# A change to a kernel

A Trainium2 kernel in Tile for eight cores. Each change is traced through the code before it is run; then its result is given, and at the end why.

## The reference

~~~python
import numpy as np
import jax
import jax.numpy as jnp
def _softmax(x, axis=-1):
    return jax.nn.softmax(x, axis=axis)
def _gelu(x):
    return jax.nn.gelu(x, approximate=True)
def _silu(x):
    return jax.nn.silu(x)
def _sigmoid(x):
    return jax.nn.sigmoid(x)
def _layernorm(x, axis=-1, eps=1e-05):
    m = jnp.mean(x, axis=axis, keepdims=True)
    v = jnp.var(x, axis=axis, keepdims=True)
    return (x - m) / jnp.sqrt(v + eps)
def _scatter_add(tgt, idx, src, axis=0):
    return tgt.at[idx].add(src)
def _segment_sum(src, seg, n):
    return jax.ops.segment_sum(src, seg, n)
kernel_name = 'mk_seq_postln_d1_jaxref_r2_00dda2'
def setup_float32(seed: int=0):
    np.random.seed(seed)
    _w = jnp.asarray
    def _L0_attn_setup():
        import jax, jax.numpy as jnp
        import numpy as np
        HEADS = 16
        NUM_LANDMARKS = 64
        PINV_ITERS = 6
        D_MODEL = 512
        def _moore_penrose_pinv(x, num_iters):
            m = x.shape[-1]
            I = jnp.eye(m, dtype=x.dtype)
            V = x
            for _ in range(num_iters):
                KV = x @ V
                V = 0.25 * V @ (13.0 * I - KV @ (15.0 * I - KV @ (7.0 * I - KV)))
            return V
        key = jax.random.key(0)
        k1, k2, k3 = jax.random.split(key, 3)
        b, n, d = (4, 2048, D_MODEL)
        hidden_states = jax.random.normal(k1, (b, n, d), dtype=jnp.float32)
        Wqkv = jax.random.normal(k2, (d, 3 * d), dtype=jnp.float32) * 0.02
        bqkv = jnp.zeros((3 * d,), dtype=jnp.float32)
        Wout = jax.random.normal(k3, (d, d), dtype=jnp.float32) * 0.02
        bout = jnp.zeros((d,), dtype=jnp.float32)
        return {'hidden_states': hidden_states, 'Wqkv': Wqkv, 'bqkv': bqkv, 'Wout': Wout, 'bout': bout}
    _L0_attn_in = _L0_attn_setup()
    def _L0_ffn_setup():
        import jax, jax.numpy as jnp
        import numpy as np
        INT8_MAX = 127.0
        def _absmax_scale(x, axes):
            amax = jnp.max(jnp.abs(x), axis=axes, keepdims=True)
            return jnp.maximum(amax, 1e-12) / INT8_MAX
        key = jax.random.key(0)
        k1, k2 = jax.random.split(key)
        lhs = jax.random.normal(k1, (4, 4096, 512), dtype=jnp.float32)
        rhs = jax.random.normal(k2, (512, 512), dtype=jnp.float32)
        return {'lhs': lhs, 'rhs': rhs}
    _L0_ffn_in = _L0_ffn_setup()
    _d = {'L0_attn_hidden_states': _L0_attn_in['hidden_states'], 'L0_attn_Wqkv': _L0_attn_in['Wqkv'], 'L0_attn_bqkv': _L0_attn_in['bqkv'], 'L0_attn_Wout': _L0_attn_in['Wout'], 'L0_attn_bout': _L0_attn_in['bout'], 'L0_ffn_rhs': _L0_ffn_in['rhs']}
    _x0 = _d['L0_attn_hidden_states']
    _d['L0_attn_hidden_states'] = jax.random.normal(jax.random.fold_in(jax.random.key(0), 1), (8, 2048, 512), dtype=_x0.dtype)
    del _x0
    return _d
def reference_float32(L0_attn_hidden_states, L0_attn_Wqkv, L0_attn_bqkv, L0_attn_Wout, L0_attn_bout, L0_ffn_rhs):
    def _L0_attn_ref(hidden_states, Wqkv, bqkv, Wout, bout):
        import jax, jax.numpy as jnp
        import numpy as np
        HEADS = 16
        NUM_LANDMARKS = 64
        PINV_ITERS = 6
        D_MODEL = 512
        def _moore_penrose_pinv(x, num_iters):
            m = x.shape[-1]
            I = jnp.eye(m, dtype=x.dtype)
            V = x
            for _ in range(num_iters):
                KV = x @ V
                V = 0.25 * V @ (13.0 * I - KV @ (15.0 * I - KV @ (7.0 * I - KV)))
            return V
        b, n, d = hidden_states.shape
        h, m = (HEADS, NUM_LANDMARKS)
        dh = d // h
        scale = 1.0 / np.sqrt(dh).astype(np.float32)
        l = n // m
        qkv = hidden_states @ Wqkv + bqkv
        q, k, v = jnp.split(qkv, 3, axis=-1)
        def to_heads(t):
            return t.reshape(b, n, h, dh).transpose(0, 2, 1, 3)
        q, k, v = (to_heads(q), to_heads(k), to_heads(v))
        q = q * scale
        q_l = q.reshape(b, h, m, l, dh).mean(axis=3)
        k_l = k.reshape(b, h, m, l, dh).mean(axis=3)
        sim1 = jnp.einsum('bhid,bhjd->bhij', q, k_l)
        sim2 = jnp.einsum('bhid,bhjd->bhij', q_l, k_l)
        sim3 = jnp.einsum('bhid,bhjd->bhij', q_l, k)
        attn1 = jax.nn.softmax(sim1, axis=-1)
        attn2 = jax.nn.softmax(sim2, axis=-1)
        attn3 = jax.nn.softmax(sim3, axis=-1)
        attn2_inv = _moore_penrose_pinv(attn2, PINV_ITERS)
        out = attn1 @ (attn2_inv @ (attn3 @ v))
        out = out.transpose(0, 2, 1, 3).reshape(b, n, d)
        out = out @ Wout + bout
        return out
    def _L0_ffn_ref(lhs, rhs):
        import jax, jax.numpy as jnp
        import numpy as np
        INT8_MAX = 127.0
        def _absmax_scale(x, axes):
            amax = jnp.max(jnp.abs(x), axis=axes, keepdims=True)
            return jnp.maximum(amax, 1e-12) / INT8_MAX
        lhs_scale = _absmax_scale(lhs, (2,))
        rhs_scale = _absmax_scale(rhs, (0,))
        q_lhs = jnp.clip(jnp.round(lhs / lhs_scale), -INT8_MAX, INT8_MAX).astype(jnp.int8)
        q_rhs = jnp.clip(jnp.round(rhs / rhs_scale), -INT8_MAX, INT8_MAX).astype(jnp.int8)
        acc = jax.lax.dot_general(q_lhs, q_rhs, (((2,), (0,)), ((), ())), preferred_element_type=jnp.int32)
        return acc.astype(jnp.float32) * lhs_scale * rhs_scale
    x = L0_attn_hidden_states
    x = _layernorm(x + _L0_attn_ref(x, L0_attn_Wqkv, L0_attn_bqkv, L0_attn_Wout, L0_attn_bout), axis=-1)
    x = _layernorm(x + _L0_ffn_ref(x, L0_ffn_rhs), axis=-1)
    return x
_drawn_inputs = setup_float32
def setup_float32(seed=0):
    import zlib
    import numpy as np
    out = dict(_drawn_inputs(seed))
    spreads = {'L0_attn_bqkv': (0.0, 0.1), 'L0_attn_bout': (0.0, 0.278)}
    factors = {'L0_attn_Wqkv': 6.864}
    for name, (base, spread) in spreads.items():
        noise = np.random.default_rng([zlib.crc32(name.encode()), seed]).standard_normal(out[name].shape)
        drawn = base * np.exp(spread * noise) if base else spread * noise
        out[name] = jnp.asarray(drawn.astype(out[name].dtype))
    for name, factor in factors.items():
        out[name] = (out[name] * factor).astype(out[name].dtype)
    return out
def setup_inputs():
    return {k: jnp.asarray(v).astype(jnp.bfloat16) for k, v in setup_float32(0).items()}
def reference(**inputs):
    out = reference_float32(**{k: v.astype(jnp.float32) for k, v in inputs.items()})
    return jax.tree.map(lambda v: v.astype(jnp.bfloat16), out)
~~~

## The kernel

This version passes the check below.

~~~python
import numpy as np
import concourse.bass as bass
import concourse.tile as tile
from concourse import mybir
from concourse.libnrt import (
    PhysicalAddress,
    get_dma_mask_from_physical,
    logical_to_physical_core_id,
)
F32 = mybir.dt.float32
BF = mybir.dt.bfloat16
I32 = mybir.dt.int32
F16 = mybir.dt.float16
ALU = mybir.AluOpType
ACTF = mybir.ActivationFunctionType
AX = mybir.AxisListType
D = 512
NT = 16
NG = 4
H = 16
EPS = 1e-5
SCALE = float(1.0 / np.sqrt(np.float32(32.0)))
MAGIC = 12582912.0
CHUNKS = [2] * 4 + [1] * 8
NS = 16
R_MIN, R_MAX = 1e-30, 1e25
C_MIN, C_MAX = 1e-3, 3e4
FLOOR = 1e-12 * float(np.sqrt(EPS))
PERIOD = 4.427
SLOT = {
    "S0": 65.930,
    "S1": 67.589,
    "E0": 67.499,
    "E1": 69.505,
    "A0": 70.286,
    "A1": 71.407,
    "N0": 71.897,
    "N1": 72.597,
    "TA": 74.833,
    "OT": 75.637,
    "Y": 78.397,
    "B1": 79.971,
    "XN": 81.011,
    "AM": 82.320,
    "SR": 83.500,
    "Q": 85.009,
    "T6": 87.952,
    "TQ": 82.974,
    "QE": 83.920,
    "U": 86.361,
    "B2": 87.718,
    "L2": 89.104,
    "X2": 89.241,
    "SB": 89.260,
    "F": 90.311,
}
SECOND = ("TQ", "QE", "U", "B2", "L2", "X2", "SB", "F")
BACK = [2.885, 2.481, 2.981, 2.873, 2.516, 3.435, 3.638, 3.749, 4.041, 4.32, 4.071, 4.868, 5.413, 4.895, 5.546, 4.936]
FRONT = [-0.47, 0.329, -0.149, 0.515, 0.475, 0.136, 0.695, 0.454, 0.93, 1.022, 1.51, 1.571, 2.096, 2.355, 2.539, 2.407]
ORDER = [
    (t, n)
    for _, t, n in sorted(
        (t * PERIOD + c + (BACK[t] if n in SECOND else FRONT[t]), t, n) for t in range(NT) for n, c in SLOT.items()
    )
]
def input_shard_spec():
    return {"L0_attn_hidden_states": (("core_a", "core_b", "hbm"), None, None)}
def _consts():
    c = np.zeros((128, 128 + 64 + 4), np.float32)
    c[:, :128] = np.eye(128)
    c[:64, 128:192] = np.eye(64)
    c[64:, 128:192] = np.eye(64)
    for j in range(4):
        c[32 * j : 32 * j + 32, 192 + j] = 1.0 / 32
    return c
def kernel(tc, ins, outs):
    nc = tc.nc
    out = outs[0]
    table = nc.inline_tensor(_consts(), name="ctab")
    mine = nc.dram_tensor("mine", [2048, D], BF)
    landing_safe = nc.dram_tensor("landing_safe", [8, 2048, D], BF)
    with tc.sbuf_pool(name="per", bufs=1) as per:
        P = {}
        def keep(name, shape, dt):
            if name not in P:
                P[name] = per.tile(shape, dt, name=name)
            return P[name]
        nc.scalar.preload_act_table_set("natural_log_exp_and_others")
        nidh = per.tile([128, 128], F16, name="nidh")
        ones_b = per.tile([128, 1], BF, name="ones_b")
        m1536 = per.tile([128, 1], F32, name="m1536")
        nc.gpsimd.memset(ones_b[:], 1.0)
        nc.gpsimd.memset(m1536[:], -1536.0)
        ctab = per.tile([128, 196], F32, name="ctab_sb")
        nc.sync.dma_start(ctab[:], table[:])
        st_i = ctab[:, 128:192]
        idb = per.tile([128, 128], BF, name="idb")
        idh = per.tile([128, 128], F16, name="idh")
        pool_m = per.tile([128, 4], BF, name="pool_m")
        nc.vector.tensor_copy(idb[:], ctab[:, 0:128])
        nc.vector.tensor_copy(pool_m[:], ctab[:, 192:196])
        nc.vector.tensor_copy(idh[:], ctab[:, 0:128])
        nc.vector.tensor_scalar(nidh[:], ctab[:, 0:128], -1.0, None, op0=ALU.mult)
        flags = per.tile([1, 8, 1], I32, name="flags")
        unsafe = per.tile([1, 1], I32, name="unsafe")
        cx = Layer(tc, ins, out, keep, idb, idh, pool_m, st_i, nidh, m1536)
        cx.phase_a(safe=False)
        with (
            tc.sbuf_pool(name="land", bufs=1, reuse_waits="tile") as lp,
            tc.sbuf_pool(name="wb", bufs=3, reuse_waits="tile") as wk,
            tc.psum_pool(name="psB", bufs=1, reuse_waits="tile") as ps,
        ):
            land = [lp.tile([128, 7, n, D], BF, name="land%d" % i) for i, n in enumerate(CHUNKS)]
            nsem = len(CHUNKS)
            with tc.collective(replica_groups=[list(range(8))], shared_outs=[l_[:] for l_ in land] + [flags[:]], sems=nsem + 1) as cc:
                def store(ci, t0, n, ot):
                    dst = lambda r: out[r, 128 * t0 : 128 * (t0 + n), :].rearrange("(j p) d -> p j d", p=128)
                    for arm in tc.SwitchCoreId([mybir.EngineType.Pool, mybir.EngineType.SP], n=512):
                        r = arm.logical % 8
                        if r == 0:
                            nc.sync.dma_start(dst(0), ot[:])
                            cc.wait_entry_barrier(synchronizes=[land[ci][:]])
                            tot = 0
                            for s in range(1, 8):
                                ps_ = logical_to_physical_core_id(arm.logical + s, arm.node_id_4, trn_type="TRN2")
                                tot += bin(get_dma_mask_from_physical(ps_, arm.pa.phys)).count("1")
                            cc.wait_inc(cc.sems[ci], tot, acquire=[land[ci][:]])
                            for j in range(n):
                                nc.sync.dma_start(
                                    out[1:8, 128 * (t0 + j) : 128 * (t0 + j + 1), :].rearrange("s p d -> p s d"), land[ci][:, :, j, :]
                                )
                        else:
                            dphys = logical_to_physical_core_id(arm.logical - r, arm.node_id_4, trn_type="TRN2")
                            pa = PhysicalAddress.from_phys(dphys, node_id=arm.node_id_4)
                            cc.remote_dma(
                                land[ci][:, r - 1], ot[:], remote_sem=cc.sems[ci], pid=pa.pnc, routing_id=pa.rid,
                                dma_engine_mask=get_dma_mask_from_physical(arm.pa.phys, dphys),
                            )
                def check(psum_tile):
                    rall = P["rall"]
                    amx = P["amx"]
                    ext = wk.tile([128, 8], F32, name="ext", bufs=1)
                    bad = wk.tile([128, 1], BF, name="bad", bufs=1)
                    flag = wk.tile([1, 1], I32, name="flag", bufs=1)
                    for k, (src, lo, hi) in enumerate(((rall, R_MIN, R_MAX), (amx, C_MIN, C_MAX))):
                        e = ext[:, 4 * k : 4 * k + 4]
                        nc.vector.tensor_reduce(e[:, 0:1], src[:], axis=AX.X, op=ALU.min)
                        nc.vector.tensor_reduce(e[:, 1:2], src[:], axis=AX.X, op=ALU.max)
                        nc.vector.tensor_scalar(e[:, 2:3], e[:, 0:1], lo, None, op0=ALU.is_lt)
                        nc.vector.tensor_scalar(e[:, 3:4], e[:, 1:2], hi, None, op0=ALU.is_gt)
                        nc.vector.tensor_tensor(e[:, 0:1], e[:, 2:3], e[:, 3:4], op=ALU.add)
                    nc.vector.tensor_tensor(bad[:], ext[:, 0:1], ext[:, 4:5], op=ALU.add)
                    pf = psum_tile()
                    nc.tensor.matmul(pf, lhsT=bad[:], rhs=ones_b[:], start=True, stop=True, skip_group_check=True)
                    nc.vector.tensor_copy(flag[:], pf)
                    cc.remote_dma_broadcast_einops(flags[:], flag[:], remote_sem=cc.sems[nsem], repeat="R p f -> S p R f")
                def verdict():
                    cc.wait_inc(cc.sems[nsem], 16, acquire=[flags[:]])
                    nc.vector.tensor_reduce(unsafe[:], flags[:].rearrange("p r f -> p (r f)"), axis=AX.X, op=ALU.max)
                cx.phase_b(wk, ps, False, CHUNKS, store, check)
                verdict()
        again = nc.values_load(unsafe[0:1, 0:1], skip_runtime_bounds_check_because="compared with zero only")
        with tc.If(again > 0):
            cx.phase_a(safe=True)
            with tc.sbuf_pool(name="wc", bufs=3) as wk, tc.psum_pool(name="psC", bufs=1) as ps:
                def hold(ci, t0, n, ot):
                    nc.sync.dma_start(mine[128 * t0 : 128 * (t0 + n), :].rearrange("(j p) d -> p j d", p=128), ot[:])
                cx.phase_b(wk, ps, True, CHUNKS, hold, None)
            with tc.collective(replica_groups=[list(range(8))], shared_outs=[landing_safe[:]], sems=1) as cs:
                cs.remote_dma_broadcast_einops(landing_safe[:], mine[:], remote_sem=cs.sems[0], repeat="R t d -> S R t d")
                cs.wait_inc(cs.sems[0], 16, acquire=[landing_safe[:]])
            nc.sync.dma_start(out[:, :, :], landing_safe[:])
class Layer:
    def __init__(self, tc, ins, out, keep, idb, idh, pool_m, st_i, nidh, m1536):
        self.tc, self.nc, self.ins, self.out, self.keep = tc, tc.nc, ins, out, keep
        self.idb, self.idh, self.pool_m, self.st_i, self.nidh, self.m1536 = idb, idh, pool_m, st_i, nidh, m1536
    def phase_a(self, safe):
        tc = self.tc
        tag = "s" if safe else "f"
        with (
            tc.sbuf_pool(name="pa" + tag, bufs=1) as pa,
            tc.sbuf_pool(name="wa" + tag, bufs=3) as wk,
            tc.psum_pool(name="psA" + tag, bufs=1) as psA,
        ):
            self._phase_a(safe, pa, wk, psA)
    def _phase_a(self, safe, pa, wk, psA):
        nc, keep, idb, idh, pool_m, st_i = self.nc, self.keep, self.idb, self.idh, self.pool_m, self.st_i
        ins = self.ins
        x_in = ins["L0_attn_hidden_states"]
        wqkv, bqkv = ins["L0_attn_Wqkv"], ins["L0_attn_bqkv"]
        wout, bout, rhs_in = ins["L0_attn_Wout"], ins["L0_attn_bout"], ins["L0_ffn_rhs"]
        def pP(shape, dt=F32):
            return psA.tile(shape, dt, name="pp", tag="pp", bufs=2)
        def pV(shape, dt=F32):
            return psA.tile(shape, dt, name="pv", tag="pv", bufs=2)
        x_nat = keep("x_nat", [128, NT, D], BF)
        xv = x_in[0].rearrange("(t p) d -> p t d", p=128)
        w_sb = pa.tile([128, 4, 3 * D], BF, name="w_sb")
        wv_ = wqkv[:].rearrange("(c p) n -> p c n", p=128)
        for i in range(8):
            nc.sync.dma_start(x_nat[:, 2 * i : 2 * i + 2, :], xv[:, 2 * i : 2 * i + 2, :])
        nc.sync.dma_start(w_sb[:, :, D : 2 * D], wv_[:, :, D : 2 * D])
        nc.sync.dma_start(w_sb[:, :, 0:D], wv_[:, :, 0:D])
        nc.sync.dma_start(w_sb[:, :, 2 * D :], wv_[:, :, 2 * D :])
        bias_bf = pa.tile([128, 12], BF, name="bias_bf")
        bv_bf = pa.tile([128, D], BF, name="bv_bf")
        bo_bf = pa.tile([128, D], BF, name="bo_bf")
        with nc.allow_non_contiguous_dma(reason="small bias load"):
            nc.gpsimd.dma_start(bias_bf[:], bqkv[:].rearrange("(c p) -> p c", p=128))
        nc.gpsimd.dma_start(bv_bf[:], bqkv[2 * D : 3 * D].partition_broadcast(128))
        nc.gpsimd.dma_start(bo_bf[:], bout[:].partition_broadcast(128))
        wo_sb = keep("wo_sb", [128, 4, D], BF)
        r_sb = pa.tile([128, 4, D], BF, name="r_sb")
        nc.sync.dma_start(r_sb[:], rhs_in[:].rearrange("(c p) n -> p c n", p=128))
        nc.sync.dma_start(wo_sb[:], wout[:].rearrange("(c p) n -> p c n", p=128))
        biasf = pa.tile([128, 12], F32, name="biasf")
        nc.vector.tensor_copy(biasf[:], bias_bf[:])
        QL = pa.tile([128, 4, 256], F16, name="QL")
        KL = keep("KL", [128, 4, 256], F16)
        nc.gpsimd.memset(QL[:], 0.0)
        nc.gpsimd.memset(KL[:], 0.0)
        BX = pa.tile([128, 8, 128], F16, name="BX")
        BVT = pa.tile([128, 8, 128], F16, name="BVT")
        BAT = pa.tile([128, 8, 128], F16, name="BAT")
        BT5 = pa.tile([128, 8, 128], F16, name="BT5")
        for b_ in (BX, BVT, BAT, BT5):
            nc.gpsimd.memset(b_[:], 0.0)
        M2 = keep("M2", [128, 8, 66], BF)
        nc.gpsimd.memset(M2[:], 0.0)
        nc.gpsimd.memset(M2[0:64, :, 64:65], 1.0)
        nc.gpsimd.memset(M2[64:128, :, 65:66], 1.0)
        v_ext = pa.tile([128, NT, 8, 65], BF, name="v_ext")
        nc.gpsimd.memset(v_ext[:, :, :, 64:65], 1.0)
        rall = keep("rall", [128, NT * NS + 8], F32)
        keep("amx", [128, NT], F32)
        xT = pa.tile([128, 4, 2048], BF, name="xT")
        xbT = pa.tile([128, 4, 64], F16, name="xbT")
        pb = pV([128, 4, 64])
        for t2 in range(NT // 2):
            pt = pP([128, 4, 256], BF)
            for j in range(2):
                t = 2 * t2 + j
                for c in range(4):
                    nc.tensor.transpose(pt[:, c, j * 128 : j * 128 + 128], x_nat[:, t, c * 128 : c * 128 + 128], idb[:])
                for c in range(4):
                    nc.tensor.matmul(
                        pb[:, c, 4 * t : 4 * t + 4], lhsT=x_nat[:, t, c * 128 : c * 128 + 128], rhs=pool_m[:],
                        start=True, stop=True, skip_group_check=True,
                    )
            if t2 % 2 == 0:
                nc.vector.tensor_copy(xT[:, :, t2 * 256 : t2 * 256 + 256], pt[:])
            else:
                nc.scalar.copy(xT[:, :, t2 * 256 : t2 * 256 + 256], pt[:])
        nc.vector.tensor_copy(xbT[:], pb[:])
        klT = pa.tile([128, 4, 64], F16, name="klT")
        for which, BDt in ((0, QL), (1, KL)):
            pl = pV([128, 4, 64])
            for dc in range(4):
                for c in range(4):
                    nc.tensor.matmul(
                        pl[:, dc, :], lhsT=w_sb[:, c, which * D + dc * 128 : which * D + dc * 128 + 128],
                        rhs=xbT[:, c, :], start=(c == 0), stop=(c == 3), skip_group_check=True,
                    )
            tmp = klT if which == 1 else wk.tile([128, 4, 64], F16, name="ltmp", bufs=1)
            nc.vector.tensor_tensor(
                tmp[:], pl[:], biasf[:, 4 * which : 4 * which + 4].unsqueeze(2).to_broadcast([128, 4, 64]), op=ALU.add
            )
            for r in range(4):
                nc.vector.tensor_copy(BDt[32 * r : 32 * r + 32, :, 64 * r : 64 * r + 64], tmp[32 * r : 32 * r + 32, :, :])
        SX = pa.tile([128, 8, 64], F16, name="SX")
        SVT = pa.tile([128, 8, 64], F16, name="SVT")
        p2 = pV([128, 8, 64])
        for pr in range(8):
            dc, hh = pr // 2, pr % 2
            nc.tensor.matmul(p2[:, pr, :], lhsT=QL[:, dc, hh * 128 : hh * 128 + 128], rhs=klT[:, dc, :],
                             start=True, stop=True, skip_group_check=True)
        mx2 = pa.tile([128, 8], F32, name="mx2")
        e2 = pa.tile([128, 8, 64], F32, name="e2")
        s2 = pa.tile([128, 8], F32, name="s2")
        nc.vector.tensor_reduce(mx2[:], p2[:], axis=AX.X, op=ALU.max)
        nc.vector.tensor_tensor(e2[:], p2[:], mx2[:].unsqueeze(2).to_broadcast([128, 8, 64]), op=ALU.subtract)
        nc.scalar.activation(e2[:], e2[:], ACTF.Exp, scale=SCALE)
        nc.vector.tensor_reduce(s2[:], e2[:], axis=AX.X, op=ALU.add)
        nc.vector.reciprocal(s2[:], s2[:])
        nc.vector.tensor_tensor(SX[:], e2[:], s2[:].unsqueeze(2).to_broadcast([128, 8, 64]), op=ALU.mult)
        halves = [(z, slice(64 * z, 64 * z + 64)) for z in (0, 1)]
        for z, sl in halves:
            nc.vector.tensor_copy(BX[sl, :, 64 * z : 64 * z + 64], SX[sl])
        pX = pV([128, 8, 128], F16)
        for pr in range(8):
            nc.tensor.transpose(pX[:, pr, :], BX[:, pr, :], idh[:])
        nc.vector.tensor_copy(BVT[:], pX[:])
        for z, sl in halves:
            nc.vector.tensor_copy(SVT[sl], pX[sl, :, 64 * z : 64 * z + 64])
        def bdmm(lhs, rhs):
            p = pV([128, 8, 64])
            for pr in range(8):
                nc.tensor.matmul(p[:, pr, :], lhsT=lhs[:, pr, :], rhs=rhs[:, pr, :], start=True, stop=True, skip_group_check=True)
            return p
        def ident_times(val, name):
            tl = pa.tile([128, 64], F16, name=name)
            nc.vector.tensor_scalar(tl[:], st_i, val, None, op0=ALU.mult)
            return tl
        i7, i15, i13 = ident_times(7.0, "i7"), ident_times(15.0, "i15"), ident_times(13.0, "i13")
        bc8 = lambda a: a.unsqueeze(1).to_broadcast([a.shape[0], 8, 64])
        S3 = pa.tile([128, 8, 64], F16, name="S3")
        S7 = pa.tile([128, 8, 64], F16, name="S7")
        for it in range(6):
            pAT = bdmm(BX, SVT)
            pA = bdmm(BVT, SX)
            nc.vector.tensor_tensor(S7[:], bc8(i7[:]), pA[:], op=ALU.subtract)
            for z, sl in halves:
                nc.scalar.copy(BAT[sl, :, 64 * z : 64 * z + 64], pAT[sl])
            pT2 = bdmm(BAT, S7)
            nc.vector.tensor_tensor(S3[:], bc8(i15[:]), pT2[:], op=ALU.subtract)
            pT4 = bdmm(BAT, S3)
            for z, sl in halves:
                nc.vector.tensor_tensor(BT5[sl, :, 64 * z : 64 * z + 64], bc8(i13[sl]), pT4[sl], op=ALU.subtract)
            pW = bdmm(BT5, SVT)
            if it < 5:
                nc.scalar.mul(SVT[:], pW[:], 0.25)
            for z, sl in halves:
                nc.vector.tensor_scalar(BVT[sl, :, 64 * z : 64 * z + 64], pW[sl], 0.25, None, op0=ALU.mult)
        kT = pa.tile([128, 4, 2048], BF, name="kT")
        qT = keep("qT", [128, 4, 2048], BF)
        wdq = keep("wdq", [128, 4, D], BF)
        rT = pa.tile([128, 4, D], BF, name="rT")
        ram = pa.tile([128, 4], F32, name="ram")
        rsc = pa.tile([128, 4], F32, name="rsc")
        rinv = pa.tile([128, 4], F32, name="rinv")
        def quant_in():
            for nn in range(4):
                pt = pP([128, 4, 128], BF)
                for c in range(4):
                    nc.tensor.transpose(pt[:, c, :], r_sb[:, c, nn * 128 : nn * 128 + 128], idb[:])
                nc.vector.tensor_copy(rT[:, nn, :], pt[:].rearrange("p a b -> p (a b)"))
                nc.vector.tensor_reduce(ram[:, nn : nn + 1], rT[:, nn, :], axis=AX.X, op=ALU.max, apply_absolute_value=True)
            nc.vector.tensor_scalar(rsc[:], ram[:], 1e-12, 1.0 / 127.0, op0=ALU.max, op1=ALU.mult)
            nc.vector.reciprocal(rinv[:], rsc[:])
            nc.vector.tensor_scalar(rsc[:], rsc[:], -1.0, None, op0=ALU.mult)
            for nn in range(4):
                rq = wk.tile([128, D], F32, name="rq", bufs=2)
                nc.vector.tensor_scalar(rq[:], rT[:, nn, :], rinv[:, nn : nn + 1], MAGIC, op0=ALU.mult, op1=ALU.add)
                nc.vector.tensor_scalar(rT[:, nn, :], rq[:], MAGIC, rsc[:, nn : nn + 1], op0=ALU.subtract, op1=ALU.mult)
        def quant_out():
            for c in range(4):
                pt = pP([128, 4, 128], BF)
                for nn in range(4):
                    nc.tensor.transpose(pt[:, nn, :], rT[:, nn, c * 128 : c * 128 + 128], idb[:])
                nc.vector.tensor_copy(wdq[:, c, :], pt[:].rearrange("p a b -> p (a b)"))
        def proj_T(dst, base, g):
            for dc in range(4):
                p = pP([128, 512])
                for c in range(4):
                    nc.tensor.matmul(p[:], lhsT=w_sb[:, c, base + dc * 128 : base + dc * 128 + 128],
                                     rhs=xT[:, c, g * 512 : g * 512 + 512], start=(c == 0), stop=(c == 3))
                bcol = biasf[:, base // 128 + dc : base // 128 + dc + 1]
                nc.scalar.activation(dst[:, dc, g * 512 : g * 512 + 512], p[:], ACTF.Identity, bias=bcol, scale=1.0)
        def proj_v(t):
            p = pP([128, 512])
            for c in range(4):
                nc.tensor.matmul(p[:], lhsT=xT[:, c, t * 128 : t * 128 + 128], rhs=w_sb[:, c, 2 * D : 3 * D],
                                 start=(c == 0), stop=(c == 3))
            nc.vector.tensor_copy(v_ext[:, t, :, 0:64], p[:].rearrange("p (a b) -> p a b", a=8))
        pU = [psA.tile([128, 4, 65], F32, name="pu%d" % i) for i in range(2)]
        def accumulate(pr, lhsT, t):
            nc.tensor.matmul(pU[pr // 4][:, pr % 4, :], lhsT=lhsT, rhs=v_ext[:, t, pr, :],
                             start=(t == 0 and pr % 4 == 0), stop=(t == NT - 1), skip_group_check=True)
        def attn3(t):
            e3 = wk.tile([128, 8, 128], BF, name="e3")
            for hf in range(2):
                ps = psA.tile([128, 4, 128], F32, name="ss", tag="ss", bufs=2)
                for k in range(2):
                    nc.tensor.matmul(ps[:, 2 * k : 2 * k + 2, :], lhsT=kT[:, 2 * hf + k, t * 128 : t * 128 + 128],
                                     rhs=QL[:, 2 * hf + k, :], start=True, stop=True, skip_group_check=True)
                nc.scalar.activation(e3[:, 4 * hf : 4 * hf + 4, :], ps[:], ACTF.Exp, scale=SCALE)
            for pr in range(8):
                accumulate(pr, e3[:, pr, :], t)
        def attn3_shifted(pr):
            dc, hh = pr // 2, pr % 2
            m3 = wk.tile([128, 4], F32, name="m3")
            m3s = wk.tile([128, 1], F32, name="m3s")
            sims = wk.tile([128, 4, 512], F32, name="sims", bufs=1)
            for g in range(NG):
                ps = psA.tile([128, 512], F32, name="ss", tag="ss", bufs=2)
                nc.tensor.matmul(ps[:], lhsT=QL[:, dc, hh * 128 : hh * 128 + 128], rhs=kT[:, dc, g * 512 : g * 512 + 512],
                                 start=True, stop=True)
                nc.vector.tensor_reduce(m3[:, g : g + 1], ps[:], axis=AX.X, op=ALU.max)
                nc.vector.tensor_copy(sims[:, g, :], ps[:])
            nc.vector.tensor_reduce(m3s[:], m3[:], axis=AX.X, op=ALU.max)
            nc.vector.tensor_scalar(m3s[:], m3s[:], -SCALE, None, op0=ALU.mult)
            e3n = wk.tile([128, 2048], BF, name="e3n", bufs=1)
            nc.scalar.activation(e3n[:], sims[:].rearrange("p a b -> p (a b)"), ACTF.Exp, bias=m3s[:], scale=SCALE)
            for t in range(NT):
                ptr = pP([128, 128], BF)
                nc.tensor.transpose(ptr[:], e3n[:, 128 * t : 128 * t + 128], idb[:])
                e3T = wk.tile([128, 128], BF, name="e3T")
                nc.vector.tensor_copy(e3T[:], ptr[:])
                accumulate(pr, e3T[:], t)
        for g in range(NG):
            proj_T(kT, D, g)
            for t in range(4 * g, 4 * g + 4):
                proj_v(t)
            if g == 1:
                quant_in()
            if g == 2:
                quant_out()
            if not safe:
                for t in range(4 * g, 4 * g + 4):
                    attn3(t)
            proj_T(qT, 0, g)
            nc.gpsimd.tensor_tensor(x_nat[:, 4 * g : 4 * g + 4, :], x_nat[:, 4 * g : 4 * g + 4, :],
                                    bo_bf[:].unsqueeze(1).to_broadcast([128, 4, D]), op=ALU.add)
        if safe:
            for pr in range(8):
                attn3_shifted(pr)
        rU = rall[:, NT * NS :]
        U = pa.tile([128, 8, 64], F16, name="U")
        for hb in range(2):
            nc.vector.reciprocal(rU[:, 4 * hb : 4 * hb + 4], pU[hb][:, :, 64])
            nc.vector.tensor_tensor(U[:, 4 * hb : 4 * hb + 4, :], pU[hb][:, :, 0:64],
                                    rU[:, 4 * hb : 4 * hb + 4].unsqueeze(2).to_broadcast([128, 4, 64]), op=ALU.mult)
        nc.vector.tensor_tensor(U[:], U[:], bv_bf[:].rearrange("p (a b) -> p a b", a=8), op=ALU.add)
        pM = bdmm(BVT, U)
        for z, sl in halves:
            nc.vector.tensor_copy(M2[sl, :, 32 * z : 32 * z + 32], pM[sl, :, 32 * z : 32 * z + 32])
    def phase_b(self, wk, psB, safe, chunks, store, check):
        nc, keep, idb, idh = self.nc, self.keep, self.idb, self.idh
        m1536 = self.m1536
        x_b, qT, wo_sb, wdq = keep("x_nat", None, None), keep("qT", None, None), keep("wo_sb", None, None), keep("wdq", None, None)
        KL, M2, rall, amx = keep("KL", None, None), keep("M2", None, None), keep("rall", None, None), keep("amx", None, None)
        nidh = self.nidh
        def pB(tag, shape, bufs, dt=F32):
            return psB.tile(shape, dt, name=tag, tag=tag, bufs=bufs)
        e1s, ons, onTs, xns, q16s, t16s, ams, us, mv2s, qTts, ots = ({} for _ in range(11))
        place = {}
        t0 = 0
        for ci, n in enumerate(chunks):
            for j in range(n):
                place[t0 + j] = (ci, t0, n, j)
            t0 += n
        trb = pB("tr", [128, 2, 512], 1, F16)
        P = {}
        def tr_half(h, dt):
            v = trb[:, h, :]
            return (v if dt == F16 else v.bitcast(dt)).rearrange("p (a b) -> p a b", a=4)
        def scores(t, hf):
            if t not in e1s:
                e1s[t] = wk.tile([128, 8, 128], BF, name="e1", bufs=4)
            tok = slice(128 * t, 128 * t + 128)
            if safe:
                ps = pB("sim", [128, 8, 64], 2)
                for k in range(2):
                    nc.tensor.matmul(ps[:, 4 * k : 4 * k + 4, :], lhsT=qT[:, 2 * hf + k, tok], rhs=KL[:, 2 * hf + k, :],
                                     start=True, stop=True, skip_group_check=True)
                m1 = wk.tile([128, 8], F32, name="m1")
                d1 = wk.tile([128, 8, 64], F32, name="d1", bufs=2)
                e1n = wk.tile([128, 8, 64], BF, name="e1n", bufs=2)
                nc.vector.tensor_reduce(m1[:], ps[:], axis=AX.X, op=ALU.max)
                nc.vector.tensor_tensor(d1[:], ps[:], m1[:].unsqueeze(2).to_broadcast([128, 8, 64]), op=ALU.subtract)
                nc.scalar.activation(e1n[:], d1[:], ACTF.Exp, scale=SCALE)
                pt = tr_half(0, BF)
                for k in range(4):
                    nc.tensor.transpose(pt[:, k, :], e1n[:, 2 * k : 2 * k + 2, :].rearrange("p a b -> p (a b)"), idb[:])
                nc.vector.tensor_copy(e1s[t][:, 4 * hf : 4 * hf + 4, :], pt)
                return
            ps = pB("sim", [128, 4, 128], 2)
            for k in range(4):
                pr = 4 * hf + k
                nc.tensor.matmul(ps[:, k, :], lhsT=KL[:, pr // 2, 128 * (pr % 2) : 128 * (pr % 2) + 128],
                                 rhs=qT[:, pr // 2, tok], start=True, stop=True, skip_group_check=True)
            P[t, "sim", hf] = ps
        def exps(t, hf):
            if not safe:
                nc.scalar.activation(e1s[t][:, 4 * hf : 4 * hf + 4, :], P[t, "sim", hf][:], ACTF.Exp, scale=SCALE)
        def attn(t, hf):
            if t not in ons:
                ons[t] = wk.tile([128, 8, 2, 32], BF, name="on")
            po = P[t, "po", hf] = pB("po", [128, 4, 66], 2)
            for k in range(4):
                nc.tensor.matmul(po[:, k, :], lhsT=e1s[t][:, 4 * hf + k, :], rhs=M2[:, 4 * hf + k, :],
                                 start=True, stop=True, skip_group_check=True)
        def norm(t, hf):
            po = P[t, "po", hf]
            r = rall[:, NS * t + 8 * hf : NS * t + 8 * hf + 8].rearrange("p (q h) -> p q h", q=4)
            nc.vector.reciprocal(r, po[:, :, 64:66])
            nc.vector.tensor_tensor(ons[t][:, 4 * hf : 4 * hf + 4], po[:, :, 0:64].rearrange("p q (h e) -> p q h e", h=2),
                                    r.unsqueeze(3).to_broadcast([128, 4, 2, 32]), op=ALU.mult)
        def attn_T(t):
            pt = P[t, "tr"] = tr_half(0, BF)
            flat = ons[t][:].rearrange("p q h e -> p (q h e)")
            for c in range(4):
                nc.tensor.transpose(pt[:, c, :], flat[:, c * 128 : c * 128 + 128], idb[:])
        def attn_T_out(t):
            onTs[t] = wk.tile([128, 4, 128], BF, name="onT")
            nc.scalar.copy(onTs[t][:], P[t, "tr"])
        def stats(p, t, name):
            mv = P[t, name] = wk.tile([128, 2], F32, name=name, bufs=4)
            st = wk.tile([128, 6], F32, name="st")
            nc.vector.bn_stats(st[:], p[:])
            nc.vector.bn_aggr(mv[:], st[:])
        def out_proj(t):
            py = P[t, "y"] = pB("yu", [128, D], 3)
            nc.tensor.matmul(py[:], lhsT=idb[:], rhs=x_b[:, t, :], start=True, stop=False)
            for k in range(4):
                nc.tensor.matmul(py[:], lhsT=onTs[t][:, k, :], rhs=wo_sb[:, k, :], start=False, stop=(k == 3))
        def centre(t):
            xns[t] = wk.tile([128, D], F32 if safe else F16, name="xn", bufs=4)
            nc.scalar.activation(xns[t][:], P[t, "y"][:], ACTF.Identity, bias=P[t, "mv"][:, 0:1], scale=-1.0)
        def absmax(t):
            nc.vector.tensor_reduce(amx[:, t : t + 1], xns[t][:], axis=AX.X, op=ALU.max, apply_absolute_value=True)
        def scales(t):
            am = ams[t] = wk.tile([128, 4], F32, name="am", bufs=6)
            nc.vector.tensor_scalar(am[:, 0:1], amx[:, t : t + 1], FLOOR, 1.0 / 127.0, op0=ALU.max, op1=ALU.mult)
            nc.vector.reciprocal(am[:, 2:3], am[:, 0:1])
        def quantise(t):
            q16s[t] = wk.tile([128, D], F16, name="q16", bufs=4)
            nc.vector.tensor_scalar(q16s[t][:], xns[t][:], ams[t][:, 2:3], 1536.0, op0=ALU.mult, op1=ALU.add)
        def residual(t):
            am = ams[t]
            t16s[t] = wk.tile([128, D], F16, name="t16", bufs=4)
            nc.gpsimd.tensor_scalar(t16s[t][:], xns[t][:], am[:, 2:3], 1.0, op0=ALU.mult, op1=ALU.mult)
            nc.gpsimd.tensor_scalar(am[:, 1:2], P[t, "mv"][:, 1:2], EPS, EPS, op0=ALU.add, op1=ALU.mult)
            nc.gpsimd.tensor_tensor(am[:, 3:4], am[:, 2:3], am[:, 2:3], op=ALU.mult)
            nc.gpsimd.tensor_tensor(am[:, 3:4], am[:, 3:4], am[:, 1:2], op=ALU.mult)
        def quant_T(t):
            pt = P[t, "tq"] = tr_half(1, F16)
            for c in range(4):
                nc.tensor.transpose(pt[:, c, :], q16s[t][:, c * 128 : c * 128 + 128], idh[:])
        def quant_T_out(t):
            qTts[t] = wk.tile([128, 4, 128], BF, name="qTt")
            if t % 2:
                nc.vector.tensor_scalar(qTts[t][:], P[t, "tq"], -1536.0, None, op0=ALU.add)
            else:
                nc.scalar.activation(qTts[t][:], P[t, "tq"], ACTF.Identity, bias=m1536[:], scale=1.0)
        def ffn(t):
            pu = P[t, "u"] = pB("yu", [128, D], 3)
            for k in range(4):
                nc.tensor.matmul(pu[:], lhsT=qTts[t][:, k, :], rhs=wdq[:, k, :], start=(k == 0), stop=False)
            nc.tensor.matmul(pu[:], lhsT=nidh[:], rhs=t16s[t][:], start=False, stop=True)
        def ln2_log(t):
            r2 = P[t, "r2"] = wk.tile([128, 4], F32, name="r2")
            nc.scalar.activation(r2[:, 2:3], P[t, "mv2"][:, 1:2], ACTF.Ln, bias=ams[t][:, 3:4], scale=1.0)
        def ln2_exp(t):
            nc.scalar.activation(P[t, "r2"][:, 3:4], P[t, "r2"][:, 2:3], ACTF.Exp, scale=-0.5)
        def ln2_bias(t):
            r2 = P[t, "r2"]
            nc.vector.scalar_tensor_tensor(r2[:, 1:2], P[t, "mv2"][:, 0:1], -1.0, r2[:, 3:4], op0=ALU.mult, op1=ALU.mult)
        def finish(t):
            r2 = P[t, "r2"]
            ci, first, n, j = place[t]
            if j == 0:
                ots[ci] = wk.tile([128, n, D], BF, name="ot%d" % n, bufs=4)
            nc.scalar.activation(ots[ci][:, j, :], P[t, "u"][:], ACTF.Identity, bias=r2[:, 1:2], scale=r2[:, 3:4])
            if j == n - 1:
                store(ci, first, n, ots[ci])
        step = {
            "S0": lambda t: scores(t, 0), "S1": lambda t: scores(t, 1), "E0": lambda t: exps(t, 0), "E1": lambda t: exps(t, 1),
            "A0": lambda t: attn(t, 0), "A1": lambda t: attn(t, 1), "N0": lambda t: norm(t, 0), "N1": lambda t: norm(t, 1),
            "TA": attn_T, "OT": attn_T_out, "Y": out_proj, "B1": lambda t: stats(P[t, "y"], t, "mv"),
            "XN": centre, "AM": absmax, "SR": scales, "Q": quantise, "T6": residual,
            "TQ": quant_T, "QE": quant_T_out, "U": ffn, "B2": lambda t: stats(P[t, "u"], t, "mv2"),
            "L2": ln2_log, "X2": ln2_exp, "SB": ln2_bias, "F": finish,
        }
        ET = mybir.EngineType
        with self.tc.manual_schedule(engines={ET.PE, ET.Activation, ET.DVE}):
            for t, name in ORDER:
                step[name](t)
                if (t, name) == (NT - 1, "U") and check is not None:
                    check(lambda: pB("po", [128, 4, 66], 2)[0:1, 0, 0:1])
~~~

## The check

Each version is built for the chip and then run in the instruction-level simulator with its race detector on. The run must end, and the outputs must be finite and agree with the reference within bounds. A version can fail by a data race, a semaphore race, a deadlock, NaN or inf, wrong values, a read of memory that it has not written, or a refusal by the build. The simulator fills memory that was never written with NaN and refuses most reads of bytes that still belong to an earlier tile. Tile gives a tile its slot at its first write; tiles of one tag take their slots in the order in which the code first writes them, while other ready work may be reordered; a deadlock over slots is found when the kernel is built.

## Change 1, to the kernel above

~~~diff
--- before.py
+++ after.py
@@ -23,7 +23,7 @@
 MAGIC = 12582912.0
 CHUNKS = [2] * 4 + [1] * 8
 NS = 16
-R_MIN, R_MAX = 1e-30, 1e25
+R_MIN, R_MAX = 1e-1, 1e25
 C_MIN, C_MAX = 1e-3, 3e4
 FLOOR = 1e-12 * float(np.sqrt(EPS))
 PERIOD = 4.427
~~~

### Trace

1. The diff has one hunk. `R_MIN, R_MAX = 1e-30, 1e25` becomes `1e-1, 1e25`. `R_MIN` is read once, in `check`, as `lo` for `src = rall`. No tile, bank, semaphore, tag or shape changes. What can change is `flag`, then `flags`, `unsafe` and the branch `tc.If(again > 0)`.

2. What does `rall` hold? `norm` writes `nc.vector.reciprocal(r, po[:, :, 64:66])`. Columns 64 and 65 of `po` are sums of 64 exponentials, because `M2[0:64, :, 64:65]` and `M2[64:128, :, 65:66]` are set to 1.0. Its last 8 columns are `rU`, reciprocals of sums over 2048 tokens (`v_ext[..., 64:65]` = 1.0). In the fast path the exponentials are unshifted.

3. Sizes: Wqkv has a spread of about 0.02 * 6.864 = 0.137, so q is near 3.1. A landmark key is a mean of 32 tokens, near 0.55, and scaled logits have a spread near 1.7. A sum of 64 exponentials is then well over 64, so r is about 0.004 to 0.016. The `rU` values are below 1/2048 or so. All lie far above 1e-30 and below 1e-1.

4. The new test: `tensor_scalar(e[:, 2:3], e[:, 0:1], lo, None, op0=ALU.is_lt)` gives 1 on practically every partition. `bad` is then at least 1, the matmul with `ones_b` gives about 128, `flag` is about 128 and the broadcast carries it to all eight cores. `verdict` takes the max, so `again > 0` holds on every core. The cores agree, so none is left alone in the second collective. The safe branch runs and overwrites `out` from `landing_safe`.

5. Does the rerun start clean? `_phase_a(safe=True)` reloads `x_nat` by DMA before adding `bo_bf` again, clears `KL` and `M2` again, and rewrites `qT`, `wdq` and `wo_sb`. No residue of the first pass is added twice. Its shifted softmax (`m3s`, `attn3_shifted`) subtracts the maximum before Exp, so nothing overflows.

6. PSUM in safe `phase_b`: `tr` [128, 2, 512] F16 is one bank, `sim` two, `po` two, `yu` three: eight banks. The branch was already built in the passing version, so the constant alters neither space nor slot order.

7. The safe branch of `scores` does something the fast one does not: `pt = tr_half(0, BF)`, four transposes into it, then a copy to `e1s[t]`. `attn_T` also uses `P[t, "tr"] = tr_half(0, BF)`, and `attn_T_out` reads that view later. `trb` is one tile allocated once, so both are the same 1 KiB per partition. Can a `scores` call come between TA(t) and OT(t) in `ORDER`?

8. By hand, t = 0: TA = 74.833 - 0.47 = 74.363 and OT = 75.637 - 0.47 = 75.167. S0 of tile 2 = 8.854 + 65.930 - 0.149 = 74.635. It falls between. The code therefore issues TA(0), S0(2), OT(0).

9. Middle trip, t = 7: TA = 30.989 + 74.833 + 0.454 = 106.276 and OT = 107.080; S0(9) = 39.843 + 65.930 + 1.022 = 106.795, between. At t = 3: TA = 88.629, S0(5) = 22.135 + 65.930 + 0.136 = 88.201, before TA, so that tile escapes. At t = 13 TA = 134.739 and S0(15) = 134.742, between by 0.003. For t = 14 and 15 no tile t + 2 exists. The FRONT differences at lag 2 lie within 0.049 to 0.853 for all t from 0 to 13 but 3, so 13 of 16 tiles are hit.

10. Does any dependency save the data? Tracking orders accesses as written: the transposes of S0(2) follow TA(0), the DVE copy follows them, and OT(0) follows them too. The view is not a fresh tile, so nothing waits for OT(0) before the overwrite. A PE transpose of 1- or 2-byte elements, as these bf16 ones are, overwrites, as the Trainium skill's PSUM page states. `nc.scalar.copy(onTs[t][:], P[t, "tr"])` thus reads transposed `e1n` of tile t + 2.

11. `onTs[0]` feeds `out_proj` with shifted exponentials between 0 and 1 in place of the normalised attention output. The layer norm and FFN carry it to `out`. All values stay finite. Accesses are ordered, so no race is seen, and every byte was written.

12. Weighing: the branch is practically certain to be taken, and the overwrite is fixed by `ORDER`. Most tokens lose their attention term and get a foreign one. The check's bounds are not printed, but such an error should exceed them. The collective in the branch is a lesser, unproven risk. The forecast is finite wrong values.

Verdict before the run: it gives wrong values (chance of passing: 8 in 100).

### Result

The version gave wrong values.

~~~text
AssertionError: relative error 1.088694e+00 > 2e-2
assert 1.088693664867148 < 0.02
~~~

## Trying a fix

Steps 7 to 11 found it: in the rerun S0 of tile t + 2 overwrites `tr_half(0, BF)` before `attn_T_out(t)` copies it, giving the relative error 1.088694 against 2e-2. Safe `scores` needs storage of its own; a tile of tag `sim` supplies it without a ninth bank.

~~~diff
--- before.py
+++ after.py
@@ -460,8 +460,8 @@
                 nc.vector.tensor_tensor(d1[:], ps[:], m1[:].unsqueeze(2).to_broadcast([128, 8, 64]), op=ALU.subtract)
                 nc.scalar.activation(e1n[:], d1[:], ACTF.Exp, scale=SCALE)
-                pt = tr_half(0, BF)
+                pt = pB("sim", [128, 4, 128], 2, BF)
                 for k in range(4):
                     nc.tensor.transpose(pt[:, k, :], e1n[:, 2 * k : 2 * k + 2, :].rearrange("p a b -> p (a b)"), idb[:])
-                nc.vector.tensor_copy(e1s[t][:, 4 * hf : 4 * hf + 4, :], pt)
+                nc.vector.tensor_copy(e1s[t][:, 4 * hf : 4 * hf + 4, :], pt[:])
                 return
             ps = pB("sim", [128, 4, 128], 2)
~~~

The view written by TA(t) is now touched by nothing else before OT(t). Safe `scores` takes two `sim` tiles per call, first `ps`, then `pt`; each slot's former readers stand earlier in the code, so no wait is circular. `pt` needs 1 KiB of a 2 KiB bank and the total stays eight banks. The remaining risk is a second fault in the rerun, such as its precision or its collective, that the overwrite hid. Chance of passing: 87 in 100.

The patched version passed the check.

The run confirms that the patch clears the failure in the simulator; the patched version was not run on a chip. The patch cures the fault, and the bound stays 1e-1. Its price is that `pt` and `ps` now share the two slots of tag `sim`. Another place to mend is the fallback's order, with OT(t) put before S0 of tile t + 2.

## Why change 1 failed

The deciding rule comes from the code: a view of a tile written once more gets no new slot, so dependencies order the accesses but cannot restore the old value. In the first kernel the same lines stood unexecuted, protected by the 1e-30 bound, which ordinary values never crossed. The values would be wrong on a chip too, since the program's own order destroys the data.

The trace in hindsight. The forecast was right, and steps 7 to 9 decided it. Recounted, every lag-2 difference but that of t = 3 (-0.379) lies in the stated range, the narrowest being 0.052 at t = 13; S1 never falls between TA and OT.

Step 3's magnitudes are estimates from the input spreads; only a minimum below 1e-1 is needed. Step 12 guessed at the bounds, which the message then gave as 2e-2. Its doubt about the branch's collective is settled for the simulator: the patched version keeps the bound of 1e-1, takes that branch by the same estimate, and leaves the collective unchanged.

To carry over. When a changed threshold makes a fallback run, trace the fallback under the fixed schedule tuned for the fast path. For each view of a tile allocated once, check in the sorted order that no second writer falls between a write and its read.
